# A change to a kernel

A Trainium2 kernel in raw Bass. Each change is traced through the code before it is run; then its result is given, and at the end why.

## The inputs

The reference program's inputs, by name, type and shape:

~~~text
x: float32 [8, 256, 512]
ctx_512: float32 [8, 256, 128]
L0_ffn_w_gate: float32 [2048, 512]
L0_ffn_w_up: float32 [2048, 512]
L0_ffn_w_down: float32 [512, 2048]
~~~

## The kernel

This version passes the check below. Parts that the changes do not touch are left out, as marked.

~~~python
from contextlib import ExitStack
import numpy as np
import concourse.bass as bass
from concourse import mybir
F32, BF16, F8, U32 = mybir.dt.float32, mybir.dt.bfloat16, mybir.dt.float8e4, mybir.dt.uint32
ALU, ACT, AX = mybir.AluOpType, mybir.ActivationFunctionType, mybir.AxisListType
P = 128
B, S, E = 8, 256, 512
NC = S // P
CTX = 128
D = 16
H, KV = E // D, CTX // D
G = H // KV
HH = H // 2
I = 2048
EC, IC = E // P, I // P
IB = 512
NB = I // IB
Q_TERMS, K_TERMS = (0, 0, 0, 1, 1, 2), (0, 1, 2, 0, 1, 0)
KROWS = D * len(Q_TERMS)
MROWS = KROWS + 3
QW = E + CTX
Q_GROUPS = ((0, 2), (2, 4), (4, 5))
BLK = 32
EPS = 1e-5
EXPONENT = 0x7F800000
MAG = 2.0 ** 22
LAG_STATS = -16
STATS_AHEAD, SOONER = 2, 4
LAG_LN = -15
LAG_QT = -14
LAG_LOW = -3
LAG_HIGH = 2
LAG_NEG = 4
LAG_M = 4
LAG_EXP = 6
LAG_PV = LAG_EXP + 1
LAG_OT = (LAG_EXP + 5, LAG_EXP + 9)
LAG_LN2 = LAG_EXP + 10
LAG_HT = LAG_LN2 + 2
LAG_FFN = LAG_LN2 + 3
LAG_DOWN = LAG_FFN + 2
STEPS = B * KV
DELAYS = (6, 5)
FIRST = LAG_STATS + DELAYS[0]
LAST = STEPS + LAG_DOWN + 2
LONE = STEPS + LAG_EXP
NORM = {"y": 0, "max": 0, "y8": 1, "yq": 1, "h": 2}
LATE_NORM = ({"y": LONE + 2, "max": LONE + 2, "y8": LONE + 2, "yq": LONE + 3, "h": LONE + 4},
             {"y": LONE + 4, "max": LONE + 5, "y8": LONE + 5, "yq": LONE + 6, "h": LONE + 7})
W_STEPS = range(FIRST, FIRST + 24)
LATE = 2
DOWN_SCALE = -32.0
def build(nc, x, ctx, w_gate, w_up, w_down, out):
    stack = ExitStack()
    with stack:
        def sb(name, shape, dt):
            return stack.enter_context(nc.sbuf_tensor(name, shape, dt))
        def ps(name, shape, dt=F32):
            return stack.enter_context(nc.psum_tensor(name, shape, dt))
        def sem(name):
            return stack.enter_context(nc.semaphore(name))
        wT = sb("wT", [P, 3, EC * I], BF16)
        xr = sb("xr", [P, B, NC, E], F32)
        qT = [sb(f"qT{i}", [MROWS, H, S], BF16) for i in range(2)]
        kT = [sb(f"kT{i}", [MROWS, KV, S], BF16) for i in range(3)]
        pt = [sb(f"pt{i}", [P, NC, G * S], F32) for i in range(2)]
        oT = sb("oT", [P, KV, S], F32)
# ... lines 69 to 93 left out
        NBK = E // BLK
        y_max, y_exp, y_inv = (sb(n, [P, NBK], F32) for n in ("y_max", "y_exp", "y_inv"))
        u_max, u_inv = (sb(n, [P, IB // BLK], F32) for n in ("u_max", "u_inv"))
        u_exp = [sb(f"u_exp{i}", [P, IB // BLK], F32) for i in range(2)]
        def part(first, words, dt):
            v = ffn[:, first:first + words]
            return v if dt == F32 else v.bitcast(dt)
# ... lines 101 to 103 left out
        u = [part(first, IB, F32) for first in (2048, 0)]
        u8, u8c, y8, y8c = (part(first, 128, F8) for first in (2816, 2944, 5120, 5248))
        uq, yq = (part(first, 256, BF16) for first in (3328, 5376))
        hT = part(5632, 512, BF16).rearrange("p (t c i) -> p t c i", t=2, c=EC)
        uT = part(4096, 512, BF16).rearrange("p (t c i) -> p t c i", t=2, c=IB // P)
        CH = 1024
        NCHUNK = 3 * I * E // (P * CH)
        WPER = NCHUNK // 3
        WB = CH // BLK
# ... lines 113 to 120 left out
        scores_ps = [ps(f"scores{i}", [P, 2 * S]) for i in range(3)]
# ... lines 122 to 124 left out
        wabs = ps("wabs", [P, CH])
# ... lines 126 to 129 left out
        q_scratch = nc.dram_tensor("q_scratch", [B, 3, QW, S], BF16).ap()
# ... lines 131 to 184 left out
        l2_shift = sem("l2_shift")
        l2_done = sem("l2_done")
        y_maxed = sem("y_maxed")
        y_exped = sem("y_exped")
        y_inved = sem("y_inved")
        y8_done = sem("y8_done")
        y8c_done = sem("y8c_done")
        yq_done = sem("yq_done")
        h_transposed = sem("h_transposed")
        gate_ready = sem("gate_ready")
        up_ready = sem("up_ready")
        th_done = sem("th_done")
        gth_done = sem("gth_done")
        u_done = sem("u_done")
        u_maxed = sem("u_maxed")
        u_exped = sem("u_exped")
        u_inved = sem("u_inved")
        u_kept = sem("u_kept")
        u8_done = sem("u8_done")
        u8c_done = sem("u8c_done")
        uq_done = sem("uq_done")
        u_transposed = sem("u_transposed")
        down_done = sem("down_done")
        down_copied = sem("down_copied")
        out_done = sem("out_done")
        out_stored = sem("out_stored")
        abank_read = sem("abank_read")
        o_copied = sem("o_copied")
        fbank_read = sem("fbank_read")
        w_loaded = [sem(f"w_loaded{i}") for i in range(3)]
        weights = (w_gate, w_up, w_down)
        def chunk_source(n):
            w, k = weights[n // WPER], n % WPER
            if n < 2 * WPER:
                return w[k * 256:(k + 1) * 256, :].rearrange("(r p) h -> p r h", p=P)
            return w[k // 2 * P:k // 2 * P + P, k % 2 * CH:k % 2 * CH + CH].rearrange("p (r h) -> p r h", r=2)
        def stage(s, lag):
            k = s - lag
            return k if 0 <= k < STEPS else None
        def batch(s, lag):
            k = s - lag
            return k // KV if 0 <= k < STEPS and k % KV == 0 else None
        def early(s, lag):
            for b, delay in enumerate(DELAYS):
                if s == lag + KV * b + delay:
                    return b
            b = batch(s, lag)
            return None if b is None or b < len(DELAYS) else b
        def first_stats(s):
            b = early(s + STATS_AHEAD, LAG_STATS)
            if b is not None and b >= SOONER:
                return b
            b = early(s, LAG_STATS)
            return b if b is not None and b < SOONER else None
        def half_batch(s, lag):
            k = s - lag
            return k // 4 if 0 <= k < STEPS and k % 4 == 0 else None
        def q_group(s):
            for b in range(B):
                for group in range(3):
                    if b < len(DELAYS) and s == LAG_QT + KV * b + DELAYS[b] + group:
                        return 3 * b + group
                    if b >= len(DELAYS) and s == LAG_QT + KV * b + (0, 3, 4)[group]:
                        return 3 * b + group
            return None
        def tile(s, lag):
            k = s - lag
            return k // NB if 0 <= k < STEPS and k % NB == 0 else None
        def norm(s, phase):
            for c in range(NC):
                if s == LATE_NORM[c][phase]:
                    return NC * (B - 1) + c
            t = tile(s, LAG_LN2 + NORM[phase])
            return None if t is None or t >= NC * (B - 1) else t
        def second_stats(s):
            if s == LONE + 1:
                return B - 1
            b = batch(s, LAG_LN2)
            return None if b == B - 1 else b
        def chunk(s, lag):
            return W_STEPS.index(s - lag) if s - lag in W_STEPS else None
        def extra_uses(s):
            i = q_group(s)
            if i is not None:
                q = ("q", i)
            else:
                q = None
            i = half_batch(s, LAG_M)
            if i is not None:
                return [q, ("m", i)]
            if q is not None:
                return [q, None]
            for half in range(2):
                b = batch(s, LAG_OT[half])
                if half == 1:
                    b = B - 1 if s == LONE else None if b == B - 1 else b
                if b is not None:
                    return [("o", 4 * b + 2 * half + c) for c in range(NC)]
            return [None, None]
        def in_q(s):
            uses, g = extra_uses(s), stage(s, LAG_PV)
            return g is not None and uses[0] is not None and uses[0][0] == "q" and pv_early(g)
        def values_last(s):
            return in_q(s) or stage(s, 0) is None
        def pv_early(g):
            return g + LAG_PV <= W_STEPS[-1] + 2
        s_bank, s_before, in_bank = {}, {}, {}
        for s in range(FIRST, LAST):
            for n in range(4):
                for kind, g in (("exp", stage(s, LAG_EXP)), ("max", stage(s, 0))):
                    if g is not None:
                        unit = (kind, 4 * g + n)
                        i = len(s_bank) % len(scores_ps)
                        s_bank[unit], s_before[unit], in_bank[i] = scores_ps[i], in_bank.get(i), unit
        a_order, f_order = [], []
        for s in range(FIRST, LAST):
            extra = extra_uses(s)
            g = stage(s, LAG_PV)
            a_order += [extra[0], ("pv", g) if g is not None and pv_early(g) else None, extra[1]]
            uh = [("u", stage(s, LAG_DOWN)), ("h", norm(s, "h"))]
            f_order += uh if s < LONE else uh[::-1]
        a_order = [use for use in a_order if use]
        f_order = [use for use in f_order if use[1] is not None]
        EARLY = sum(use[0] == "pv" for use in a_order)
# ... lines 309 to 312 left out
        def _(sp):
            sp.dma_start(xr[:, 0], x[0].rearrange("(c p) e -> p c e", p=P)).then_inc(x_loaded[0], 16)
            sp.dma_start(qc[:, :, E:QW], ctx[0].rearrange("(c p) e -> p c e", p=P)).then_inc(ctx_loaded, 16)
            for s in range(FIRST, LAST):
                b = early(s, LAG_STATS + 1)
                if b is not None and b + 1 < B:
                    if b + 1 == B - LATE:
                        sp.wait_ge(w_norm, NCHUNK)
                        sp.wait_ge(w_max, NCHUNK)
                    sp.dma_start(xr[:, b + 1], x[b + 1].rearrange("(c p) e -> p c e", p=P)).then_inc(x_loaded[b + 1], 16)
                i = q_group(s - 1)
                if i is not None and i % 3 == 2:
                    b = i // 3
                    sp.wait_ge(abank_read, a_read["q", 3 * b + 2])
                    sp.dma_start(q_scratch[b].rearrange("t (c r) s -> r (t c) s", r=P),
                                 qTs[:, :, :, :].rearrange("r t c s -> r (t c) s")).then_inc(q_stored, 16)
                b = 0 if q_group(s - 1) == 2 else batch(s, LAG_LOW) or None
                if b is not None:
                    sp.wait_ge(q_stored, 16 * (b + 1))
                    if b >= 1:
                        sp.wait_ge(qT_low, 192 * b)
                    if b >= 2:
                        sp.wait_ge(sexp_ready, 4 * (KV * (b - 2) + 4))
                        sp.wait_ge(smax_ready, 4 * (KV * (b - 2) + 4))
                    for t in range(6):
                        rows = slice(D * t, D * t + D)
                        qsrc = q_scratch[b, Q_TERMS[t], 0:E, :].rearrange("(h d) s -> d h s", d=D)
                        ksrc = q_scratch[b, K_TERMS[t], E:QW, :].rearrange("(h d) s -> d h s", d=D)
                        sp.dma_start(qT[b % 2][rows, 0:16, :], qsrc[:, 0:16, :]).then_inc(qT_low, 16)
                        sp.dma_start(kT[b % 3][rows, :, :], ksrc).then_inc(qT_low, 16)
                b = batch(s, LAG_HIGH)
                if b is not None:
                    if b >= 1:
                        sp.wait_ge(qT_high, 96 * b)
                    if b >= 2:
                        sp.wait_ge(sexp_ready, 4 * KV * (b - 1))
                    for t in range(6):
                        rows = slice(D * t, D * t + D)
                        qsrc = q_scratch[b, Q_TERMS[t], 0:E, :].rearrange("(h d) s -> d h s", d=D)
                        sp.dma_start(qT[b % 2][rows, 16:32, :], qsrc[:, 16:32, :]).then_inc(qT_high, 16)
                i = half_batch(s, LAG_M)
                if i is not None:
                    b, h = i // 2, i % 2 * HH
                    sp.wait_ge(abank_read, a_read["m", i])
                    for t in range(3):
                        sp.dma_start(qT[b % 2][KROWS + t:KROWS + t + 1, h:h + HH, :], mT[t * HH:t * HH + HH, :]).then_inc(m_loaded, 16)
                v = stage(s, LAG_DOWN + 1)
                if v is not None and v % NB == NB - 1:
                    t = v // NB
                    sp.wait_ge(out_done, t + 1)
                    sp.dma_start(out[t // NC, (t % NC) * P:(t % NC + 1) * P, :], xr[:, t // NC, t % NC]).then_inc(out_stored, 16)
            sp.wait_ge(out_stored, 16 * B * NC)
        @block.gpsimd
        def _(pool):
# ... lines 367 to 380 left out
            def blocks(t):
                return t.rearrange("p (n o) -> p n o", o=BLK)
            def spread(t):
                n = t.shape[-1]
                return t.rearrange("p (n o) -> p n o", o=1).broadcast_to([P, n, BLK])
            def scale_u(s):
                v = stage(s, LAG_FFN + 1)
                if v is not None:
                    pool.wait_ge(u_inved, v + 1)
                    pool.wait_ge(u8c_done, v)
                    gp.tensor_tensor(blocks(u8), blocks(u[v % 2]), spread(u_inv[:, :]), ALU.mult, saturate=False).then_inc(u8_done, 1)
            def scale_y(s):
                t = norm(s, "y8")
                if t is not None:
                    pool.wait_ge(y_inved, t + 1)
                    pool.wait_ge(y8c_done, t)
                    gp.tensor_tensor(blocks(y8), blocks(y), spread(y_inv[:, :]), ALU.mult, saturate=False).then_inc(y8_done, 1)
            def second_scale(s):
                b = second_stats(s)
                if b is not None:
                    pool.wait_ge(l2_aggr, NC * (b + 1))
                    gp.tensor_scalar(veps2[:, :], meanvar2[:, :, 1], EPS, None, ALU.add).then_inc(l2_veps, 1)
                    pool.wait_ge(l2_veps, b + 1)
                    pool.wait_ge(l2_done, NC * b)
                    gp.tensor_tensor(rstd2[:, :], veps2[:, :], neghalf[:, :], ALU.pow).then_inc(l2_rstd, 1)
                    pool.wait_ge(l2_rstd, b + 1)
                    for c in range(NC):
                        gp.tensor_scalar(shift2[:, c:c + 1], meanvar2[:, c, 0:1], -1.0, rstd2[:, c:c + 1], ALU.mult, ALU.mult).then_inc(l2_shift, 1)
            def restore_u(s):
                v = stage(s, LAG_FFN + 1)
                if v is not None:
                    pool.wait_ge(u8c_done, v + 1)
                    pool.wait_ge(u_transposed, v)
                    gp.tensor_tensor(blocks(uq), blocks(u8c), spread(u_exp[v % 2][:, :]), ALU.mult).then_inc(uq_done, 1)
            def restore_y(s):
                t = norm(s, "yq")
                if t is not None:
                    pool.wait_ge(y8c_done, t + 1)
                    pool.wait_ge(h_transposed, t)
                    gp.tensor_tensor(blocks(yq), blocks(y8c), spread(y_exp[:, :]), ALU.mult).then_inc(yq_done, 1)
            def add_down(v):
                if v is not None and v % NB == NB - 1 and v < STEPS - 1:
                    pool.wait_ge(down_copied, v // NB + 1)
                    xt = xr[:, v // NB // NC, v // NB % NC]
                    gp.tensor_tensor(xt, xt, res[:, :], ALU.add).then_inc(out_done, 1)
            def add_heads(use):
                if use and use[0] == "o":
                    i = use[1]
                    b, half, c = i // 4, i // 2 % 2, i % 2
                    pool.wait_ge(abank_read, a_read["o", i])
                    xh = xr[:, b, c, half * 256:half * 256 + 256]
                    gp.tensor_tensor(xh, xh, att[:, c].rearrange("p h d -> p (h d)"), ALU.add).then_inc(x1_done, 1)
            for s in range(FIRST, LONE):
# ... lines 434 to 443 left out
                    pool.wait_ge(n_two, b + 1)
                    gp.tensor_tensor(ns[:, :, 2, :], nres[:, :, :], ns[:, :, 1, :], ALU.subtract).then_inc(n_three, 1)
                scale_u(s)
                scale_y(s)
                n = chunk(s, 0)
                if n is not None:
                    pool.wait_ge(w_loaded[n % 3], 16 * (n // 3 + 1))
                    pool.wait_ge(w_inv, n + 1)
                    if n >= 2:
                        pool.wait_ge(w_sum, n - 1)
                    gp.tensor_tensor(blocks(wy[n % 2]), blocks(wnat[n % 3]), spread(winv[n % 2][:, :]), ALU.mult).then_inc(w_norm, 1)
                n = chunk(s, 2)
                if n is not None:
                    pool.wait_ge(w_clipped, n + 1)
                    gp.tensor_tensor(blocks(wq[n % 3]), blocks(wq[n % 3]), spread(wexp[n % 3][:, :]), ALU.mult).then_inc(w_scaledback, 1)
                second_scale(s)
                restore_u(s)
                restore_y(s)
                add_down(stage(s, LAG_DOWN + 1))
                b = first_stats(s)
                if b is not None:
                    pool.wait_ge(ln_aggr, 2 * (b + 1))
                    gp.tensor_scalar(veps[:, :], meanvar[:, :, 1], EPS, None, ALU.add).then_inc(ln_veps, 1)
                    pool.wait_ge(ln_veps, b + 1)
                    pool.wait_ge(ln_done, 2 * b)
                    gp.tensor_tensor(rstd[:, :], veps[:, :], neghalf[:, :], ALU.pow).then_inc(ln_rstd, 1)
                    pool.wait_ge(ln_rstd, b + 1)
                    for c in range(NC):
                        gp.tensor_scalar(shift[:, c:c + 1], meanvar[:, c, 0:1], -1.0, rstd[:, c:c + 1], ALU.mult, ALU.mult).then_inc(ln_shift, 1)
                for use in extra_uses(s):
                    add_heads(use)
            for s in range(LONE, LAST):
                uses = extra_uses(s)
                scale_u(s)
                add_heads(uses[0])
                restore_u(s)
                add_heads(uses[1])
                restore_y(s)
                scale_y(s)
                second_scale(s)
                if s > LONE:
                    add_down(stage(s, LAG_DOWN + 2))
        @block.scalar
        def _(act):
            sc = nc.scalar
            wg = wT[:, :, :].rearrange("p w (c i) -> p w c i", c=EC)
            wd = wT[:, 2, :].rearrange("p (c o) -> p c o", c=IC)
            def load_weights(n):
                act.dma_start(wnat[n % 3].rearrange("p (r h) -> p r h", r=2), chunk_source(n)).then_inc(w_loaded[n % 3], 16)
            def exps(s, n):
                g = stage(s, LAG_EXP)
                if g is None:
                    return
                if n == 0 and g >= 2:
                    act.wait_ge(pv_done, g - 1)
                tc, hp = n // 2, n % 2
                act.wait_ge(sexp_ready, 4 * g + n + 1)
                sc.activation(pt[g % 2][:, tc, hp * 512:hp * 512 + 512], s_bank["exp", 4 * g + n][:, :], ACT.Exp,
                              scale=float(D) ** -0.5).then_inc(exp_done, 1)
            def q_term(use, term):
                if not use or use[0] != "q":
                    return
                b, (first, last) = use[1] // 3, Q_GROUPS[use[1] % 3]
                if term == 0 and first == 0:
                    act.wait_ge(q_stored, 16 * b)
                act.wait_ge((q_transposed, q_less_one, q_less_two)[term], use[1] + 1)
                sc.activation(qTs[:, term, first:last, :].rearrange("p q s -> p (q s)"), abank[:, 0:(last - first) * S],
                              ACT.Copy).then_inc((q_one, q_two, abank_read)[term], 1)
                if term == 2 and last == QW // P and b + 1 < B:
                    act.wait_ge(q_transposed, 3 * (b + 1))
                    act.wait_ge(va_set, NC * (b + 1))
                    act.dma_start(qc[:, :, E:QW], ctx[b + 1].rearrange("(c p) e -> p c e", p=P)).then_inc(ctx_loaded, 16)
            def attended(s):
                g = stage(s, LAG_PV)
                if g is not None:
                    act.wait_ge(pv_done, g + 1)
                    if g >= KV:
                        act.wait_ge(o_transposed, 4 * (g // KV - 1) + 2 * (g % KV // 4) + 2)
                    if pv_early(g):
                        sc.activation(oT[:, g % KV, :], abank[:, 0:S], ACT.Copy).then_inc(abank_read, 1)
                    else:
                        sc.activation(oT[:, g % KV, :], obank, ACT.Copy).then_inc(o_copied, 1)
            def extra(use):
                if use and use[0] == "m":
                    act.wait_ge(m_transposed, use[1] + 1)
                    act.wait_ge(m_loaded, 48 * use[1])
                    sc.activation(mT[:, :], abank_bf[0:3 * HH, 0:S], ACT.Copy).then_inc(abank_read, 1)
            def copy_down(s):
                v = stage(s, LAG_DOWN + 1)
                if v is not None and v % NB == NB - 1 and v < STEPS - 1:
                    act.wait_ge(down_done, v + 1)
                    act.wait_ge(out_done, v // NB)
                    sc.activation(res[:, :], down_ps, ACT.Copy, scale=DOWN_SCALE).then_inc(down_copied, 1)
            def tanh_gate(s):
                v = stage(s, LAG_FFN)
                if v is not None:
                    act.wait_ge(gate_ready, v + 1)
                    act.wait_ge(gth_done, v)
                    sc.activation(th, gate_ps[:, :], ACT.Tanh, scale=-2.0).then_inc(th_done, 1)
            def silu_gate(s):
                v = stage(s, LAG_FFN)
                if v is not None:
                    act.wait_ge(gate_ready, v + 1)
                    act.wait_ge(gth_done, v)
                    act.wait_ge(u_done, v - 1)
                    sc.activation((gth, th)[v % 2], gate_ps[:, :], ACT.Silu, scale=-4.0).then_inc(gth_done, 1)
            def copy_u(s):
                v = stage(s, LAG_DOWN)
                if v is not None:
                    act.wait_ge(u_transposed, v + 1)
                    if norm(s, "h") is not None:
                        act.wait_ge(h_transposed, norm(s, "h") + 1)
                    if v >= 2:
                        act.wait_ge(down_done, v - 1)
                    sc.activation(uT[:, v % 2].rearrange("p c i -> p (c i)"), fbank_bf[:, 0:IB], ACT.Copy).then_inc(fbank_read, 1)
            def copy_h(s):
                t = norm(s, "h")
                if t is not None:
                    act.wait_ge(h_transposed, t + 1)
                    if t >= 2:
                        act.wait_ge(up_ready, NB * (t - 1))
                    sc.activation(hT[:, t % 2].rearrange("p c i -> p (c i)"), hbank_bf[:, 0:E], ACT.Copy).then_inc(fbank_read, 1)
            def normalise(s):
                t = norm(s, "y")
                if t is not None:
                    act.wait_ge(l2_shift, t + 1)
                    act.wait_ge(y8_done, t)
                    sc.activation(y, xr[:, t // NC, t % NC], ACT.Identity, bias=shift2[:, t % NC:t % NC + 1],
                                  scale=rstd2[:, t % NC:t % NC + 1]).then_inc(l2_done, 1)
# ... lines 573 to 575 left out
            for i in range(3):
                sc.activation(kT[i][KROWS:MROWS, :, :].rearrange("p h s -> p (h s)"),
                              ident[KROWS:MROWS, 0:1].broadcast_to([MROWS - KROWS, KV * S]),
                              ACT.Copy, scale=0.0, bias=1.0).then_inc(k_ones, 1)
            for s in range(FIRST, LONE):
                uses = extra_uses(s)
                n = chunk(s, 1)
# ... lines 583 to 592 left out
                tanh_gate(s)
                extra(uses[0])
                q_term(uses[0], 0)
                exps(s, 1)
# ... lines 597 to 614 left out
                exps(s, 3)
                m_copy = half_batch(s, LAG_M) is not None and uses[0] is None
                if m_copy:
                    extra(uses[1])
                if values_last(s) and not in_q(s):
                    attended(s)
                normalise(s)
                if in_q(s):
                    attended(s)
                else:
                    q_term(uses[0], 2)
                if not m_copy:
                    extra(uses[1])
                b = early(s, LAG_LN)
                if b is not None:
                    act.wait_ge(ln_shift, 2 * (b + 1))
                    act.wait_ge(q_transposed, 3 * b)
                    for c in range(NC):
                        sc.activation(qc[:, c, 0:E], xr[:, b, c], ACT.Identity, bias=shift[:, c:c + 1],
                                      scale=rstd[:, c:c + 1]).then_inc(ln_done, 1)
                    act.wait_ge(ctx_loaded, 16 * (b + 1))
                    act.wait_ge(va_one, 1)
                    if b >= 4:
                        act.wait_ge(pv_done, KV * (b - 3))
                    for c in range(NC):
                        sc.activation(va[:, b % 4, c, :, 0:D], qc[:, c, E:QW].rearrange("p (h d) -> p h d", d=D),
                                      ACT.Copy).then_inc(va_set, 1)
            for s in range(LONE, LAST):
                attended(s)
                silu_gate(s)
                copy_h(s)
                copy_u(s)
                copy_down(s)
                normalise(s)
        @block.vector
        def _(dve):
            ve = nc.vector
            def block_max(out_, in_):
                return ve.tensor_reduce(out_, in_.rearrange("p (n o) -> p n o", o=BLK), AX.X, ALU.max,
                                        apply_absolute_value=True)
            def exponent(out_, in_):
                return ve.tensor_scalar(out_.bitcast(U32), in_.bitcast(U32), EXPONENT, None, ALU.bitwise_and)
            def inverse(out_, in_, power):
                return ve.tensor_scalar(out_.bitcast(U32), in_.bitcast(U32), -1.0, float((254 - power) << 23),
                                        ALU.mult, ALU.add)
            def row_max(s, n):
                g = stage(s, 0)
                if g is None:
                    return
                b, hp, c = g // KV, n // 2, n % 2
                if n == 0 and g % 4 == 0 and b >= 2:
                    dve.wait_ge(n_res, 2 * (b - 2) + g % KV // 4 + 1)
                dve.wait_ge(smax_ready, 4 * g + n + 1)
                h = G * (g % KV) + 2 * hp
                scores = s_bank["max", 4 * g + n][:, :].rearrange("p (h s) -> p h s", h=2)
                ve.tensor_reduce(nm[:, b % 2, c, h:h + 2], scores, AX.X, ALU.max, negate=True).then_inc(max_done, 1)
            def normalise_heads(use):
                if not use or use[0] != "o":
                    return
                i = use[1]
                ot = abank[:, :].rearrange("p (h d) -> p h d", d=32)
                dve.wait_ge(o_transposed, i + 1)
                ve.reciprocal(rden[:, :], ot[:, :, D]).then_inc(den_done, 1)
                dve.wait_ge(den_done, i + 1)
                if i >= 2:
                    dve.wait_ge(x1_done, i - 1)
                ve.tensor_tensor(att[:, i % 2], ot[:, :, 0:D],
                                 rden[:, :].rearrange("p (h o) -> p h o", o=1).broadcast_to([P, 16, D]),
                                 ALU.mult).then_inc(abank_read, 1)
            def weights_max(s):
                n = chunk(s, 0)
                if n is not None:
                    dve.wait_ge(w_loaded[n % 3], 16 * (n // 3 + 1))
                    block_max(wmax[:, :], wnat[n % 3]).then_inc(w_max, 1)
            def weights_exponent(s):
                n = chunk(s, 0)
                if n is not None:
                    dve.wait_ge(w_max, n + 1)
                    if n >= 3:
                        dve.wait_ge(w_scaledback, n - 2)
                    exponent(wexp[n % 3][:, :], wmax[:, :]).then_inc(w_exp, 1)
            def weights_inverse(s):
                n = chunk(s, 0)
                if n is not None:
                    dve.wait_ge(w_exp, n + 1)
                    if n >= 2:
                        dve.wait_ge(w_norm, n - 1)
                    inverse(winv[n % 2][:, :], wexp[n % 3][:, :], -2).then_inc(w_inv, 1)
            def weights_add(s):
                n = chunk(s, 1)
                if n is not None:
                    dve.wait_ge(w_abs, n + 1)
                    if n >= 1:
                        dve.wait_ge(w_rounded, n)
                    ve.scalar_tensor_tensor(wsum, wabs[:, :], 1.5 * MAG, wy[n % 2], ALU.max, ALU.add).then_inc(w_sum, 1)
            def weights_round(s):
                n = chunk(s, 1)
                if n is not None:
                    dve.wait_ge(w_sum, n + 1)
                    if n >= 3:
                        dve.wait_ge(w_transposed, n - 2)
                    ve.scalar_tensor_tensor(wq[n % 3], wabs[:, :], 1.5 * MAG, wsum, ALU.max, ALU.subtract).then_inc(w_rounded, 1)
            def weights_clip(s):
                n = chunk(s, 2)
                if n is not None:
                    dve.wait_ge(w_rounded, n + 1)
                    ve.tensor_scalar(wq[n % 3], wq[n % 3], 6.0, -6.0, ALU.min, ALU.max).then_inc(w_clipped, 1)
            def clip_u(s):
                v = stage(s, LAG_FFN + 1)
                if v is not None:
                    dve.wait_ge(u8_done, v + 1)
                    dve.wait_ge(uq_done, v)
                    ve.tensor_scalar(u8c, u8, 7.5 / 64, -7.5 / 64, ALU.min, ALU.max, saturate=False).then_inc(u8c_done, 1)
            late_max, late_exp = scores_ps[0][:, 0:IB // BLK], scores_ps[0][:, IB // BLK:2 * IB // BLK]
            def max_u(s):
                vb = stage(s, LAG_FFN + 1)
                if vb is not None:
                    dve.wait_ge(u_done, vb + 1)
                    block_max(late_max if s >= LONE else u_max[:, :], u[vb % 2]).then_inc(u_maxed, 1)
            def exponent_u(s):
                vb = stage(s, LAG_FFN + 1)
                if vb is not None:
                    dve.wait_ge(u_maxed, vb + 1)
                    if vb >= 2:
                        dve.wait_ge(uq_done, vb - 1)
                    exponent(u_exp[vb % 2][:, :], u_max[:, :]).then_inc(u_exped, 1)
            def scales_u(s):
                vb = stage(s, LAG_FFN + 1)
                if vb is not None:
                    dve.wait_ge(u_maxed, vb + 1)
                    exponent(late_exp, late_max).then_inc(u_exped, 1)
                    dve.wait_ge(u_exped, vb + 1)
                    dve.wait_ge(u8_done, vb)
                    inverse(u_inv[:, :], late_exp, 4).then_inc(u_inved, 1)
                    dve.wait_ge(uq_done, vb - 1)
                    exponent(u_exp[vb % 2][:, :], late_max).then_inc(u_kept, 1)
            def inverse_u(s):
                vb = stage(s, LAG_FFN + 1)
                if vb is not None:
                    dve.wait_ge(u_exped, vb + 1)
                    dve.wait_ge(u8_done, vb)
                    inverse(u_inv[:, :], u_exp[vb % 2][:, :], 4).then_inc(u_inved, 1)
            def second_stats_rows(s):
                bs = second_stats(s)
                if bs is not None:
                    dve.wait_ge(x1_done, 4 * bs + 4)
                    dve.wait_ge(l2_aggr, NC * bs)
                    for c in range(NC):
                        ve.bn_stats(stats2[:, c], xr[:, bs, c]).then_inc(l2_stats, 1)
            def second_aggregate(s):
                bs = second_stats(s)
                if bs is not None:
                    dve.wait_ge(l2_veps, bs)
                    dve.wait_ge(l2_shift, NC * bs)
                    for c in range(NC):
                        dve.wait_ge(l2_stats, NC * bs + c + 1)
                        ve.bn_aggr(meanvar2[:, c], stats2[:, c]).then_inc(l2_aggr, 1)
            def multiply_gate(s):
                vg = stage(s, LAG_FFN)
                if vg is not None:
                    dve.wait_ge(th_done, vg + 1)
                    dve.wait_ge(u_done, vg)
                    ve.scalar_tensor_tensor(gth, th, 1.0, gate_ps[:, :], ALU.add, ALU.mult).then_inc(gth_done, 1)
            def multiply_up(s):
                vg = stage(s, LAG_FFN)
                if vg is not None:
                    dve.wait_ge(up_ready, vg + 1)
                    dve.wait_ge(gth_done, vg + 1)
                    if vg >= 2:
                        dve.wait_ge(u8_done, vg - 1)
                        dve.wait_ge(u_maxed, vg - 1)
                    ve.tensor_tensor(u[vg % 2], gth, up_ps[:, :], ALU.mult).then_inc(u_done, 1)
            def multiply_silu(s):
                vg = stage(s, LAG_FFN)
                if vg is not None:
                    dve.wait_ge(up_ready, vg + 1)
                    dve.wait_ge(gth_done, vg + 1)
                    dve.wait_ge(u8_done, vg - 1)
                    dve.wait_ge(u_maxed, vg - 1)
                    ve.scalar_tensor_tensor(u[vg % 2], (gth, th)[vg % 2], -0.5, up_ps[:, :], ALU.mult, ALU.mult).then_inc(u_done, 1)
            def clip_y(s):
                t1 = norm(s, "yq")
                if t1 is not None:
                    dve.wait_ge(y8_done, t1 + 1)
                    dve.wait_ge(yq_done, t1)
                    ve.tensor_scalar(y8c, y8, 7.5 / 64, -7.5 / 64, ALU.min, ALU.max, saturate=False).then_inc(y8c_done, 1)
            for s in range(FIRST, LONE):
                uses = extra_uses(s)
# ... lines 803 to 808 left out
                max_u(s)
                normalise_heads(uses[0])
                exponent_u(s)
                second_stats_rows(s)
# ... lines 813 to 815 left out
                multiply_gate(s)
                beside_y = norm(s, "yq") is not None and stage(s, 0) is not None
                if not beside_y:
                    clip_u(s)
# ... lines 820 to 829 left out
                weights_round(s)
                normalise_heads(uses[1])
                b = first_stats(s)
                if b is not None:
# ... lines 834 to 838 left out
                if t is not None:
                    dve.wait_ge(l2_done, t + 1)
                    block_max(y_max[:, :], y).then_inc(y_maxed, 1)
                    dve.wait_ge(y_maxed, t + 1)
                    dve.wait_ge(yq_done, t)
                    exponent(y_exp[:, :], y_max[:, :]).then_inc(y_exped, 1)
                if b is not None:
                    for c in range(NC):
                        dve.wait_ge(ln_stats, 2 * b + c + 1)
                        dve.wait_ge(ln_veps, b)
                        dve.wait_ge(ln_done, 2 * b)
                        ve.bn_aggr(meanvar[:, c], stats[:, c]).then_inc(ln_aggr, 1)
                if t is not None:
                    dve.wait_ge(y_exped, t + 1)
                    inverse(y_inv[:, :], y_exp[:, :], 4).then_inc(y_inved, 1)
            dve.wait_ge(exp_done, 4 * STEPS)
            for s in range(LONE, LAST):
                uses = extra_uses(s)
                v = stage(s, LAG_DOWN + 1)
                if v == STEPS - 1:
                    dve.wait_ge(down_done, v + 1)
                    ve.scalar_tensor_tensor(xr[:, v // NB // NC, v // NB % NC], down_ps, DOWN_SCALE,
                                            xr[:, v // NB // NC, v // NB % NC], ALU.mult, ALU.add).then_inc(out_done, 1)
                max_u(s)
                normalise_heads(uses[0])
                scales_u(s)
                clip_y(s)
                multiply_silu(s)
                normalise_heads(uses[1])
                clip_u(s)
                second_stats_rows(s)
                second_aggregate(s)
                t = norm(s, "max")
                if t is not None:
                    dve.wait_ge(l2_done, t + 1)
                    block_max(y_max[:, :], y).then_inc(y_maxed, 1)
                    dve.wait_ge(y_maxed, t + 1)
                    dve.wait_ge(yq_done, t)
                    exponent(y_exp[:, :], y_max[:, :]).then_inc(y_exped, 1)
                    dve.wait_ge(y_exped, t + 1)
                    inverse(y_inv[:, :], y_exp[:, :], 4).then_inc(y_inved, 1)
        @block.tensor
        def _(pe):
            te = nc.tensor
            pe.wait_ge(id_one, 1)
            pe.wait_ge(idf_one, 1)
            def max_scores(s, n):
                g = stage(s, 0)
                if g is None:
                    return
                b, kv, hp, c = g // KV, g % KV, n // 2, n % 2
                if n == 0 and kv == 0:
                    pe.wait_ge(qT_low, 192 * (b + 1))
                if n == 0 and kv == 4:
                    pe.wait_ge(qT_high, 96 * (b + 1))
                kind, before = s_before["max", 4 * g + n] or (None, 0)
                if kind == "max":
                    pe.wait_ge(max_done, before + 1)
                if kind == "exp":
                    pe.wait_ge(exp_done, before + 1)
                for j in range(2):
                    last = te.matmul(s_bank["max", 4 * g + n][:, j * S:j * S + S], qT[b % 2][0:KROWS, G * kv + 2 * hp + j, c * P:c * P + P],
                                     kT[b % 3][0:KROWS, kv, :], start=True, stop=True)
                last.then_inc(smax_ready, 1)
            def exp_scores(s, n):
# ... lines 904 to 906 left out
                b, kv, tc, hp = g // KV, g % KV, n // 2, n % 2
                if n == 0 and g == 0:
                    pe.wait_ge(k_ones, 3)
                if n == 0 and kv % 4 == 0:
                    pe.wait_ge(m_loaded, 48 * (g // 4 + 1))
                kind, before = s_before["exp", 4 * g + n] or (None, 0)
                if kind == "max":
                    pe.wait_ge(max_done, before + 1)
                if kind == "exp":
                    pe.wait_ge(exp_done, before + 1)
                h = G * kv + 2 * hp
                te.matmul(s_bank["exp", 4 * g + n][:, :], kT[b % 3][0:MROWS, kv, tc * P:tc * P + P],
                          qT[b % 2][0:MROWS, h:h + 2, :].rearrange("p h s -> p (h s)"), start=True, stop=True).then_inc(sexp_ready, 1)
            def extra(use):
                if not use:
                    return
                kind, i = use
                if kind == "q":
                    b, (first, end) = i // 3, Q_GROUPS[i % 3]
                    pe.wait_ge(ln_done, 2 * (b + 1))
                    pe.wait_ge(ctx_loaded, 16 * (b + 1))
                    pe.wait_ge(abank_read, a_read[use] - 1)
                    for q in range(first, end):
                        for c in range(NC):
                            at = (q - first) * S + c * P
                            last = te.matmul(abank[:, at:at + P], qc[:, c, q * P:q * P + P], identf[:, :], is_transpose=True,
                                             start=(at == 0), stop=(q == end - 1 and c == NC - 1))
                    last.then_inc(q_transposed, 1)
                if kind == "m":
                    pe.wait_ge(n_three, i + 1)
                    pe.wait_ge(abank_read, a_read[use] - 1)
                    for c in range(NC):
                        last = te.transpose(abank_bf[0:3 * HH, c * P:c * P + P], ns[:, c].rearrange("p t h -> p (t h)"), ident[:, :])
                    last.then_inc(m_transposed, 1)
                if kind == "o":
                    b, half, c = i // 4, i // 2 % 2, i % 2
                    pe.wait_ge(abank_read, a_read[use] - 1)
                    g = KV * b + 4 * half + 3
                    if not pv_early(g):
                        pe.wait_ge(o_copied, g + 1 - EARLY)
                    for j in range(4):
                        last = te.transpose(abank[:, j * P:j * P + P], oT[:, 4 * half + j, c * P:c * P + P], identf[:, :])
                    last.then_inc(o_transposed, 1)
            def q_less(use, term):
                if not use or use[0] != "q":
                    return
                first, end = Q_GROUPS[use[1] % 3]
                pe.wait_ge(minus_one, 1)
                pe.wait_ge((q_one, q_two)[term], use[1] + 1)
                te.matmul(abank[:, 0:(end - first) * S], minus[:, :], qTs[:, term, first:end, :].rearrange("p q s -> p (q s)"),
                          start=False, stop=True, skip_group_check=True).then_inc((q_less_one, q_less_two)[term], 1)
            def values(s):
                g = stage(s, LAG_PV)
                if g is not None:
# ... lines 961 to 964 left out
                    else:
                        pe.wait_ge(fbank_read, f_before(s + 1 if s < LONE else s))
                    if g == EARLY:
                        pe.wait_ge(w_rounded, NCHUNK)
# ... lines 969 to 975 left out
                    last.then_inc(pv_done, 1)
            def f_before(s):
                return sum(stage(r, LAG_DOWN) is not None for r in range(FIRST, s)) + sum(norm(r, "h") is not None for r in range(FIRST, s))
            def late_values(s):
                return max(0, (STEPS if s >= LONE else s - LAG_PV) - EARLY)
            def gate(s):
                vf = stage(s, LAG_FFN)
                if vf is not None:
                    t, col = vf // NB, vf % NB * IB
                    if vf == 0:
                        pe.wait_ge(w_placed, NCHUNK)
                    pe.wait_ge(fbank_read, f_read["h", t])
                    pe.wait_ge(gth_done, vf)
                    for c in range(EC):
                        last = te.matmul(gate_ps[:, :], hT[:, t % 2, c, :], wT[:, 0, c * I + col:c * I + col + IB],
                                         start=(c == 0), stop=(c == EC - 1))
                    last.then_inc(gate_ready, 1)
            def u_transposes(s):
                vd = stage(s, LAG_DOWN)
                if vd is not None:
                    pe.wait_ge(uq_done, vd + 1)
                    pe.wait_ge(fbank_read, f_before(s))
                    pe.wait_ge(o_copied, late_values(s))
                    for j in range(IB // P):
                        last = te.transpose(fbank_bf[:, j * P:(j + 1) * P], uq[:, j * P:(j + 1) * P], ident[:, :])
                    last.then_inc(u_transposed, 1)
            def h_transposes(s):
                tn = norm(s, "h")
                if tn is not None:
                    pe.wait_ge(yq_done, tn + 1)
                    pe.wait_ge(fbank_read, f_before(s))
                    pe.wait_ge(o_copied, late_values(s))
                    if tn == 0:
                        pe.wait_ge(w_rounded, NCHUNK)
                    for j in range(EC):
                        last = te.transpose(hbank_bf[:, j * P:j * P + P], yq[:, j * P:j * P + P], ident[:, :])
                    last.then_inc(h_transposed, 1)
            def up(s):
                vf = stage(s, LAG_FFN)
                if vf is not None:
                    pe.wait_ge(u_done, vf)
                    t, col = vf // NB, vf % NB * IB
                    for c in range(EC):
                        last = te.matmul(up_ps[:, :], hT[:, t % 2, c, :], wT[:, 1, c * I + col:c * I + col + IB],
                                         start=(c == 0), stop=(c == EC - 1))
                    last.then_inc(up_ready, 1)
            def down(s):
                v = stage(s, LAG_DOWN)
                if v is not None:
                    blk = v % NB
                    pe.wait_ge(fbank_read, f_read["u", v])
                    if blk == 0:
                        pe.wait_ge(down_copied, v // NB)
                    for j in range(IB // P):
                        c = blk * (IB // P) + j
                        last = te.matmul(down_ps, uT[:, v % 2, j, :], wT[:, 2, c * E:c * E + E],
                                         start=(c == 0), stop=(c == IC - 1))
                    last.then_inc(down_done, 1)
            for s in range(FIRST, LONE):
                uses = extra_uses(s)
                exp_scores(s, 0)
                max_scores(s, 0)
                gate(s)
                extra(uses[0])
                exp_scores(s, 1)
                max_scores(s, 1)
                u_transposes(s)
                if stage(s, 0) is not None:
                    h_transposes(s)
                up(s)
                if stage(s, 0) is None:
                    h_transposes(s)
                q_less(uses[0], 0)
                exp_scores(s, 2)
# ... lines 1050 to 1056 left out
                if not in_q(s):
                    q_less(uses[0], 1)
                m_first = half_batch(s, LAG_M) is not None and uses[0] is None
                if m_first:
                    extra(uses[1])
                if values_last(s) and not in_q(s):
                    values(s)
                down(s)
                if in_q(s):
                    values(s)
                if not m_first:
                    extra(uses[1])
                n = chunk(s, 3)
                if n is not None:
                    pe.wait_ge(w_scaledback, n + 1)
                    if n >= 2:
                        pe.wait_ge(w_placed, n - 1)
                    for j in range(CH // P):
                        last = te.transpose(wbank[n % 2][:, j * P:(j + 1) * P], wq[n % 3][:, j * P:j * P + P], ident[:, :])
                    last.then_inc(w_transposed, 1)
            for s in range(LONE, LAST):
                uses = extra_uses(s)
                values(s)
                gate(s)
                extra(uses[0])
                if s == LONE:
                    u_transposes(s)
                    h_transposes(s)
                up(s)
                extra(uses[1])
                if s > LONE:
                    if stage(s, LAG_DOWN) is not None:
                        down(s - 1)
                    u_transposes(s)
                    h_transposes(s)
                if stage(s, LAG_DOWN) == STEPS - 1:
                    down(s)
_INS = ["x", "ctx_512", "L0_ffn_w_gate", "L0_ffn_w_up", "L0_ffn_w_down"]
def kernel(**inputs):
    import concourse.bacc as bacc
    from concourse.bass_utils import run_bass_kernel_spmd
    nc = bacc.Bacc("TRN2", target_bir_lowering=False, num_devices=1)
    arrays, args = {}, []
    for name in _INS:
        a = np.ascontiguousarray(inputs[name])
        arrays[f"in_{name}"] = a
        args.append(nc.dram_tensor(f"in_{name}", a.shape, mybir.dt.from_np(a.dtype), kind="ExternalInput").ap())
    args.append(nc.dram_tensor("out_0", (B, S, E), F32, kind="ExternalOutput").ap())
    build(nc, *args)
    r = run_bass_kernel_spmd(nc, [arrays], core_ids=[0])
    return r.results[0]["out_0"]
~~~

## The check

Each version is built for the chip and then run in the instruction-level simulator with its race detector on. The run must end, and the outputs must be finite and agree with the reference within bounds. A version can fail by a data race, a semaphore race, a deadlock, NaN or inf, wrong values, a read of memory that it has not written, or a refusal by the build. The simulator fills memory that was never written with NaN and refuses most reads of bytes that still belong to an earlier tile.

## Change 1, to the kernel above

~~~diff
--- before.py
+++ after.py
@@ -47,7 +47,7 @@
 LONE = STEPS + LAG_EXP
 NORM = {"y": 0, "max": 0, "y8": 1, "yq": 1, "h": 2}
 LATE_NORM = ({"y": LONE + 2, "max": LONE + 2, "y8": LONE + 2, "yq": LONE + 3, "h": LONE + 4},
-             {"y": LONE + 4, "max": LONE + 5, "y8": LONE + 5, "yq": LONE + 6, "h": LONE + 7})
+             {"y": LONE + 4, "max": LONE + 4, "y8": LONE + 4, "yq": LONE + 5, "h": LONE + 6})
 W_STEPS = range(FIRST, FIRST + 24)
 LATE = 2
 DOWN_SCALE = -32.0
@@ -200,6 +200,7 @@
         u_exped = sem("u_exped")
         u_inved = sem("u_inved")
         u_kept = sem("u_kept")
+        y_kept = sem("y_kept")
         u8_done = sem("u8_done")
         u8c_done = sem("u8c_done")
         uq_done = sem("uq_done")
@@ -257,7 +258,7 @@
             t = tile(s, LAG_LN2 + NORM[phase])
             return None if t is None or t >= NC * (B - 1) else t
         def second_stats(s):
-            if s == LONE + 1:
+            if s == LONE:
                 return B - 1
             b = batch(s, LAG_LN2)
             return None if b == B - 1 else b
@@ -459,7 +460,8 @@
                 second_scale(s)
                 restore_u(s)
                 restore_y(s)
-                add_down(stage(s, LAG_DOWN + 1))
+                if s < LONE - 1:
+                    add_down(stage(s, LAG_DOWN + 1))
                 b = first_stats(s)
                 if b is not None:
                     pool.wait_ge(ln_aggr, 2 * (b + 1))
@@ -474,15 +476,14 @@
                     add_heads(use)
             for s in range(LONE, LAST):
                 uses = extra_uses(s)
+                add_heads(uses[0])
                 scale_u(s)
-                add_heads(uses[0])
-                restore_u(s)
                 add_heads(uses[1])
                 restore_y(s)
+                restore_u(s)
                 scale_y(s)
                 second_scale(s)
-                if s > LONE:
-                    add_down(stage(s, LAG_DOWN + 2))
+                add_down(stage(s, LAG_DOWN + 2))
         @block.scalar
         def _(act):
             sc = nc.scalar
@@ -642,10 +643,13 @@
             for s in range(LONE, LAST):
                 attended(s)
                 silu_gate(s)
+                if s < LONE + 4:
+                    normalise(s)
                 copy_h(s)
                 copy_u(s)
+                if s >= LONE + 4:
+                    normalise(s)
                 copy_down(s)
-                normalise(s)
         @block.vector
         def _(dve):
             ve = nc.vector
@@ -726,6 +730,7 @@
                     dve.wait_ge(uq_done, v)
                     ve.tensor_scalar(u8c, u8, 7.5 / 64, -7.5 / 64, ALU.min, ALU.max, saturate=False).then_inc(u8c_done, 1)
             late_max, late_exp = scores_ps[0][:, 0:IB // BLK], scores_ps[0][:, IB // BLK:2 * IB // BLK]
+            late_ymax, late_yexp = scores_ps[0][:, 32:32 + NBK], scores_ps[0][:, 64:64 + NBK]
             def max_u(s):
                 vb = stage(s, LAG_FFN + 1)
                 if vb is not None:
@@ -862,21 +867,22 @@
                 max_u(s)
                 normalise_heads(uses[0])
                 scales_u(s)
+                normalise_heads(uses[1])
+                multiply_silu(s)
                 clip_y(s)
-                multiply_silu(s)
-                normalise_heads(uses[1])
                 clip_u(s)
                 second_stats_rows(s)
                 second_aggregate(s)
                 t = norm(s, "max")
                 if t is not None:
                     dve.wait_ge(l2_done, t + 1)
-                    block_max(y_max[:, :], y).then_inc(y_maxed, 1)
+                    block_max(late_ymax, y).then_inc(y_maxed, 1)
                     dve.wait_ge(y_maxed, t + 1)
+                    exponent(late_yexp, late_ymax).then_inc(y_exped, 1)
+                    dve.wait_ge(y_exped, t + 1)
+                    inverse(y_inv[:, :], late_yexp, 4).then_inc(y_inved, 1)
                     dve.wait_ge(yq_done, t)
-                    exponent(y_exp[:, :], y_max[:, :]).then_inc(y_exped, 1)
-                    dve.wait_ge(y_exped, t + 1)
-                    inverse(y_inv[:, :], y_exp[:, :], 4).then_inc(y_inved, 1)
+                    exponent(y_exp[:, :], late_ymax).then_inc(y_kept, 1)
         @block.tensor
         def _(pe):
             te = nc.tensor
@@ -1082,13 +1088,13 @@
                 if s == LONE:
                     u_transposes(s)
                     h_transposes(s)
+                extra(uses[1])
                 up(s)
-                extra(uses[1])
                 if s > LONE:
                     if stage(s, LAG_DOWN) is not None:
                         down(s - 1)
+                    h_transposes(s)
                     u_transposes(s)
-                    h_transposes(s)
                 if stage(s, LAG_DOWN) == STEPS - 1:
                     down(s)
 _INS = ["x", "ctx_512", "L0_ffn_w_gate", "L0_ffn_w_up", "L0_ffn_w_down"]
~~~

### Trace

1. The diff, in order.
- `LATE_NORM[1]`: max, y8, yq and h each move one step earlier.
- New semaphore `y_kept`.
- `second_stats` for batch 7 moves from `LONE + 1` to `LONE`.
- Pool, early loop: `add_down` is skipped at `LONE - 1`.
- Pool, late loop: the heads go around `scale_u`, `restore_y` before `restore_u`, and `add_down` is unconditional.
- Scalar, late loop: `normalise` goes ahead of the copies for `s < LONE + 4`, otherwise ahead of `copy_down`.
- Vector: new views `late_ymax` and `late_yexp` of `scores_ps[0]`; the heads, `multiply_silu` and `clip_y` are reordered; the y scale chain uses the late views and a final `y_kept`.
- Tensor, late loop: `extra(uses[1])` before `up`; `h_transposes` before `u_transposes` when `s > LONE`.

2. Constants: STEPS=64, LONE=70, LAG_PV=7, LAG_LN2=16, LAG_FFN=19, LAG_DOWN=21, LAST=87. Tile 13 has y at 68, y8 and yq at 69, h at 70. Tile 14 has y, max and y8 at 72, yq at 73, h at 74. Tile 15 now has y, max and y8 at 74, yq at 75, h at 76. `gate` first uses tile 15 at vf=60, s=79, after its copy.

3. Can batch 7 statistics run at 70? `extra_uses(70)` is o30 and o31. Vector runs both `normalise_heads`, and Pool adds both before `second_scale(70)`. `second_stats_rows` waits x1_done 32. Pool reaches `add_heads(31)` after `scale_u(70)`, which needs u_inved 51 from `scales_u(70)`, ahead in the Vector order. `second_scale` waits l2_done 14, given by `normalise(68)`. This chain closes.

4. Does s=70 block on the Tensor queue? The order is values, gate (vf=51), o30, u_transposes (vd=49), h_transposes (t=13), o31, up. The inputs uq_done 50 and yq_done 14 come from Pool at 69. o31 needs the abank reading of o30, which Vector makes before `scales_u`. `multiply_silu(70)` needs up_ready 52, and `up` needs u_done 51 from s=69. Pool `restore_u(70)` needs u_transposed 50, which is earlier in the Tensor order. No cycle appears.

5. The deferred `add_down`: `stage(69,22)` and `stage(70,23)` are both 47, so tile 11 is added once, at 70. `copy_down` next overwrites `res` for v=51 at s=73 and waits out_done 12. SP waits for 12 at 69 but issues no later load on which the pipeline depends. v=59 falls at s=82, and v=63 stays on Vector at s=85. Counts agree.

6. The late y views: columns 32:48 and 64:80 of `scores_ps[0]`, beside 0:16 and 16:32. Can matmuls still use the bank? Vector waits `exp_done, 4 * STEPS` before the late loop, and its own max reductions are behind it. `block_max` writes 32:48 before `exponent` reads it, after y_maxed. `inverse` reads `late_yexp` after y_exped. The writes to these views are 4-byte PSUM writes by Vector, with at most one PSUM tensor input each: legal.

7. Could `y_inv` be overwritten while Pool reads it? For t=15, l2_done 16 requires `normalise(74)`, which waited y8_done 15, so `scale_y(72)` is over. For `y_exp`, `yq_done, t` guards the write. `restore_y` does not wait y_kept, but waits y8c_done t+1, from a `clip_y` one step later on the same Vector queue, which the Trainium skill's ScalarE/VectorE queue statement (PSUM page) calls strict FIFO. At 74 the required yq_done 15 comes from `restore_y(73)`, whose y8c_done 15 comes from `clip_y(73)`. No deadlock.

8. Overwriting `y`: `normalise(74)` waits y8_done 15, which implies y_inved 15 and hence y_maxed 15. Both readers of tile 14 are over. Scalar's move is harmless here: `normalise(72)` waits l2_shift 15, already 16 after step 70.

9. Pool at 73: `restore_y` needs y8c_done 15 and h_transposed 14. `clip_y` now stands after `multiply_silu(73)`, which needs u8_done 53 from `scale_u(72)`. `restore_u(73)` follows with u8c_done 54 and u_transposed 53. All come from earlier or independent work.

10. The transposes for `s > LONE`. The Tensor queue now issues `h_transposes(s)` and then `u_transposes(s)`. Scalar issues `copy_h(s)` and then `copy_u(s)`. Take s=74: t=14, vd=53.
- `h_transposes` writes `hbank_bf[:, 0:512]` and gives h_transposed 15.
- `u_transposes` waits uq_done 54 (`restore_u(73)`), `fbank_read, f_before(74)` and o_copied, then writes `fbank_bf[:, 0:512]`.
- `copy_h` waits `act.wait_ge(h_transposed, t + 1)` and up_ready 52, then reads `hbank_bf`.
`f_before(74)` sums only steps below 74, so it excludes `copy_h(74)`. Conversely `copy_h` has no wait on u_transposed. Is the Scalar read ordered with the Tensor write by another semaphore? uq_done 54 depends on Pool and Vector work of step 73, o_copied ended at 70, and `copy_h`'s up_ready 52 is old. Nothing orders them.

11. Do the two regions share a bank? Their definitions are left out. Visible: `scores_ps` takes three banks and `wabs` (1024 fp32) two; abank, gate and up are each used as up to 512 fp32, so one each. That is all eight. `down_ps` accumulates across a whole tile and needs a bank that transposes do not disturb. The h and u regions and `obank` are left with the other half of `wabs`. Supporting lines: `h_transposes` waits w_rounded for tile 0, and both transposes wait the same `fbank_read` and o_copied. Most telling, `copy_u` waits `h_transposed, norm(s, "h") + 1` although it reads only `fbank_bf`. That wait guarded the old order, u then h, where h was still being written while u was read. With h first the mirror wait is needed in `copy_h` and is absent.

12. The Trainium skill's PSUM page says two engines on one bank × quadrant collide even at disjoint columns, Tensor write against Scalar read included. Before the change, h_transposed came after the u transposes in the in-order matmul stream, so `copy_h` was covered. Step 70 keeps that order. Step 76 (t=15, vd=55) repeats the exposure of 74.

13. Remaining: `down(s-1)` waits f_read["u"], counted with h before u at s ≥ LONE, matching Scalar's copy order. The left-out part of `values` ends at s=70 and does not touch step 74.

14. Weighing: counts, deadlock paths and the y buffers close. The `copy_h(74)` read against the `u_transposes(74)` write in one PSUM bank has no ordering, and the two are ready back to back. The reservation is that the bank views are inferred. Forecast: a data race by bank conflict, first at s=74.

Verdict before the run: it fails with a data race (chance of passing: 14 in 100).

### Result

The version failed with a data race.

~~~text
PsumBankConflict: PSUM bank conflict (core 0): PE WRITE(wabs) and the earlier Activation READ(wabs) both use PSUM bank 7, partitions 0-31, and nothing orders them: the earlier instruction is Activation instruction #674 and engine PE is only synchronized with Activation instructions through #672.
Prior Instruction I-3055 : ACT Activation wait:S[up_ready]>=52 out=[dt.bfloat16@ffn_set+11264:[[12288, 128], [1, 512]]] in=[dt.bfloat16@wabs_set+1024:[[2048, 128], [1, 512]], 0, 1, 0] func=ActivationFunctionType.Copy  update:S[fbank_read]++1
Current Instruction I-9961 :  PE Matmult wait:S[o_copied]>=55 out=[dt.bfloat16@wabs_set+1536:[[2048, 128], [1, 128]]] in=[dt.bfloat16@ident_set:[[128, 128], [1, 128]], dt.bfloat16@ffn_set+6656:[[12288, 128], [1, 128]]] start_tensor_calc=True stop_tensor_calc=True is_transpose=True tile_size=(128, 128) tile_position=(0, 0) 
~~~

## Trying a fix

Steps 10 to 12 found it: up_ready>=52 marks copy_h at s=74 (t=14), and the PE write at wabs_set+1536 reads uq for u_transposes(74), both in bank 7. A repair must order copy_h before u_transposes; a PE wait keeps h first.

~~~diff
--- before.py
+++ after.py
@@ -1001,5 +1001,5 @@
                 if vd is not None:
                     pe.wait_ge(uq_done, vd + 1)
-                    pe.wait_ge(fbank_read, f_before(s))
+                    pe.wait_ge(fbank_read, f_before(s) + (1 if s > LONE and norm(s, "h") is not None else 0))
                     pe.wait_ge(o_copied, late_values(s))
                     for j in range(IB // P):
~~~

At s=74 and s=76 the extra count is copy_h's increment, the first of its step, so its read ends before the u write. copy_h needs only the h transposes and old up_ready counts, both ahead of the new wait, so no cycle forms. Step 70 keeps u before h and takes no extra count. copy_u still waits u_transposed. The main risk is a hidden second fault in the reordered late loops. Chance of passing: 88 in 100.

The patched version passed the check.

The pass confirms that ordering `copy_h` before `u_transposes` cures the fault in the simulator; the patched version was not run on a chip. The u transposes of such a step now wait until that copy is done, and h stays first. A wait on `u_transposed` in `copy_h` would order the pair too, the other way round, so the try's "must" is too strict. The try's "needs only" is false: `silu_gate(s)` stands ahead in Scalar's queue and waits `gate_ready` and `u_done`. Those counts close too.

## Why change 1 failed

The deciding rule, from the message and the Trainium skill's PSUM page, is order per bank and quadrant, not per address. Before the change `u_transposes(s)` came first, so `h_transposed`, posted later in the in-order matmul stream, covered both `copy_h` and `copy_u`. After it h comes first in the late steps past `LONE`, and neither `copy_h(s)` nor `u_transposes(s)` waits for the other. The page measures a Tensor write against a Scalar read as an error with wrong data, so a chip would be harmed whenever the two overlap (not run).

The trace in hindsight. The forecast was right, and by the real cause. Step 10 decided it: the step, the tile and the missing count all match the message.

Step 11 is false in one phrase, "the mirror wait is needed in `copy_h`": the patched version has none there and orders the pair by a larger `fbank_read` count on Tensor. Its placing of the banks rested on left-out definitions and inference; the message settles it for the h and u regions, both in `wabs`, bank 7, and shows nothing of `obank` and `down_ps`. Step 13 leaned on `f_read`, whose definition is left out, and on the left-out part of `values`.

The exposure at step 76 is real by the code, but the first run stopped before it; the patch covers it too. The passes of steps 3 to 9 are borne out by the patched version in the simulator.

To carry over. When two transposes into one PSUM bank swap their issue order, check that the copy out of each is ordered against the writes of the other, either before or after them. A count that sums only earlier steps does not include the copy made in the same step.
